# A change to a kernel

A Trainium2 kernel in raw Bass. Each change is traced through the code before it is run; then its result is given, and at the end why.

## The inputs

From the reference program:

~~~python
kernel_name = 'mk_flamingo_gated_d2_seqx_r8_7b5e3c'
~~~

The reference program's inputs, by name, type and shape:

~~~text
x: float32 [128, 64, 128]
ctx_1024: float32 [128, 64, 128]
g_xattn: float32 [2]
g_ffn: float32 [2]
L0_xattn_Wq: float32 [128, 128]
L0_xattn_bq: float32 [128]
L0_xattn_Wk: float32 [128, 128]
L0_xattn_bk: float32 [128]
L0_xattn_Wv: float32 [128, 128]
L0_xattn_bv: float32 [128]
L0_xattn_Wo: float32 [128, 128]
L0_xattn_bo: float32 [128]
L0_ffn_gate_weight: float32 [8, 128]
L0_ffn_W1: float32 [8, 128, 512]
L0_ffn_b1: float32 [8, 512]
L0_ffn_W2: float32 [8, 512, 128]
L0_ffn_b2: float32 [8, 128]
L0_ffn_Ws1: float32 [128, 512]
L0_ffn_bs1: float32 [512]
L0_ffn_Ws2: float32 [512, 128]
L0_ffn_bs2: float32 [128]
L1_xattn_Wq: float32 [128, 128]
L1_xattn_bq: float32 [128]
L1_xattn_Wk: float32 [128, 128]
L1_xattn_bk: float32 [128]
L1_xattn_Wv: float32 [128, 128]
L1_xattn_bv: float32 [128]
L1_xattn_Wo: float32 [128, 128]
L1_xattn_bo: float32 [128]
L1_ffn_gate_weight: float32 [32, 128]
L1_ffn_e_score_correction_bias: float32 [32]
L1_ffn_experts_gate_up: float32 [32, 128, 128]
L1_ffn_experts_down: float32 [32, 128, 64]
L1_ffn_shared_gate_w: float32 [128, 128]
L1_ffn_shared_up_w: float32 [128, 128]
L1_ffn_shared_down_w: float32 [128, 128]
~~~

## The kernel

This version passes the check below. Parts that the changes do not touch are left out, as marked.

~~~python
import concourse.bass as bass
from concourse import mybir
from contextlib import ExitStack
import math
F32 = mybir.dt.float32
F32R = mybir.dt.float32r
F16 = mybir.dt.float16
I32 = mybir.dt.int32
ALU = mybir.AluOpType
ACT = mybir.ActivationFunctionType
AX = mybir.AxisListType
NB, L, D = 128, 64, 128
# ... lines 13 to 23 left out
FC = F0 // 128
WC0 = F0 + FC * D
RC0 = WC0 + FC + 1
# ... lines 27 to 38 left out
w_loaded0 w_loaded1 w0_hi w0_lo w_hi w_lo h_done gelu_done h_hi0 act_hi h_hi1 h_lo0 h_lo1 y_done0 y_done1 y_out0 y_out1
# ... lines 40 to 47 left out
def need(eng, sem, n):
    if isinstance(n, int) and n <= START:
        return
    eng.wait_ge(sem, n)
def group(i):
    return bass.ds(i * TG, TG)
def has(j):
    return not isinstance(j, int) or 0 <= j < G
def attention(nc, sem, P, W, XH, XL, SC, xT, ctxT, scratch, x1_dram):
    with ExitStack() as ctx:
        def sb(name, shape, dt):
            return ctx.enter_context(nc.sbuf_tensor(name, shape, dt))
# ... lines 60 to 108 left out
        def groups(eng, body, ahead=2, before=None):
# ... lines 110 to 114 left out
            with eng.Fori(1, (G - ahead) // 2) as r:
# ... lines 116 to 122 left out
        def _(sp):
# ... lines 124 to 149 left out
            def body(i, p):
# ... lines 151 to 156 left out
                if has(i + 1):
                    if isinstance(i, int) and i == -1:
# ... lines 159 to 167 left out
        def _(pool):
            nc.gpsimd.memset(VH[:], 0.0).then_inc(zeroed, 1)
            nc.gpsimd.memset(VL[:], 0.0).then_inc(zeroed, 1)
            def halves(i, t):
# ... lines 172 to 174 left out
                nc.gpsimd.tensor_tensor(zh[:, b], ES[:, b, :, 0:L // 2], ES[:, b, :, L // 2:L],
                                        ALU.add).then_inc(halved, 1)
# ... lines 177 to 196 left out
        def _(dve):
# ... lines 198 to 213 left out
            def v_evac(j, p):
                dve.wait_ge(v_done, START + j + 1)
                need(dve, v_scaled, START + (TPG * j - TPG))
                nc.vector.tensor_tensor(v32[:, p], BA.rearrange("p (t c) -> p t c", t=TPG),
                                        W["bv0"][:].unsqueeze(1).to_broadcast([128, TPG, 128]),
                                        ALU.add).then_inc(v_out, 1)
# ... lines 220 to 227 left out
            def scale_v(j, p, t):
                b, n = t % 2, TPG * j + t
                dve.wait_ge(halved, START + n + 1)
                nc.vector.tensor_reduce(zz[:, b], zh[:, b], AX.X, ALU.add).then_inc(summed, 1)
# ... lines 232 to 246 left out
            def x1(j, p):
                dve.wait_ge(projected, START + j + 1)
                dve.wait_ge(r_loaded[p], START + 8 * (j - p) + 16)
                nc.vector.scalar_tensor_tensor(out=x1s[:, p, :], in0=BC, scalar=W["bo0"][:, 0:1],
                                               in1=x1s[:, p, :], op0=ALU.add,
                                               op1=ALU.add).then_inc(x1_done, 1)
# ... lines 253 to 295 left out
        def _(act):
# ... lines 297 to 300 left out
            def rstd(j, bank, sq, var, log, rst):
                act.wait_ge(var, START + j + 1)
                nc.scalar.activation(sq[:], bank, ACT.Ln, bias=W["eps"][:, 0:1]).then_inc(log, 1)
# ... lines 304 to 313 left out
            def v_high(j, t):
                b, n = t % 2, TPG * j + t
                act.wait_ge(v_scaled, START + n + 1)
                if isinstance(j, int) and j == 0 and t == 0:
# ... lines 318 to 368 left out
        def _(pe):
# ... lines 370 to 398 left out
                if t == 0:
                    pe.wait_ge(stacked[p], START + STACK // 2 * (i - p) + STACK)
                need(pe, exped16, START + (n - 1))
                for u in range(2):
                    c0 = 128 * t + 64 * u
                    for g in range(QG):
                        last = nc.tensor.matmul(
                            S[b][64 * u:64 * u + 64, g // 2, 256 * (g % 2):256 * (g % 2) + 256],
                            KS[:, p, g, c0:c0 + 64], QM[:, p, g, :, c0:c0 + 64], start=True, stop=True)
                last.then_inc(scored, 1)
            def pv(j, t):
                b, n = t % 2, TPG * j + t
                pe.wait_ge(v_lo, START + 4 * n + 4)
                pe.wait_ge(e_lo, START + n + 1)
                need(pe, o_out, START + n)
                for a in range(2):
                    for h in range(8):
                        for k, (v, e) in enumerate(((VH, EH), (VL, EH), (VH, EL))):
                            last = nc.tensor.matmul(BO[:, 64 * a:64 * a + 64], v[:, b, 8 * a + h, :],
                                                    e[:, b, 8 * a + h, :],
                                                    start=(h == 0 and k == 0), stop=(h == 7 and k == 2))
                last.then_inc(pv_done, 1)
            def project(j):
                pe.wait_ge(o_out, START + TPG * j + TPG)
                pe.wait_ge(k_out, START + (min(j + 3, G) if isinstance(j, int) else j + 3))
                need(pe, logits_out, START + j)
                out = BC.rearrange("p (t u l) -> p u t l", t=TPG, u=2)
                for u in range(2):
                    for a in range(2):
                        last = nc.tensor.matmul(out[:, u], W["wo0"][:, u, a, :], OS[:, :, a, :],
                                                start=(a == 0), stop=(a == 1))
                last.then_inc(projected, 1)
            def logits(j):
                pe.wait_ge(normed2, START + j + 1)
                pe.wait_ge(k_out, START + (min(j + 4, G) if isinstance(j, int) else j + 4))
                for t in range(TPG):
                    last = nc.tensor.matmul(BC[:, E0 * t:E0 * t + E0], xn2[:, 128 * t:128 * t + 128],
                                            W["gw0"][:], start=True, stop=True)
                last.then_inc(routed, 1)
            def body(i, p):
                for t in range(TPG):
                    j, _, tj = back(i, p, t, 2)
                    if has(j):
                        pv(j, tj)
                    if t < TPG - 1 and has(i):
                        score(i, p, t + 1)
                    if t == TPG - 1 and has(i + 1):
                        score(i + 1, 1 - p, 0)
                    if t == 0 and has(i + 1):
                        v_proj(i + 1, 1 - p)
                    if t == 0 and has(i - 2):
                        var_2(i - 2)
                    if t == 1 and has(i + 2):
                        mean_1(i + 2, p)
                    if t == 1 and has(i - 2):
                        logits(i - 2)
                    if t == 2 and has(i - 1):
                        project(i - 1)
                    if t == 2 and has(i + 2):
                        var_1(i + 2)
                    if t == 3 and has(i - 1):
                        mean_2(i - 1, 1 - p)
                    if t == 3 and has(i + 2):
                        q_proj(i + 2)
                        k_proj(i + 2, p)
            groups(pe, body)
def first_ffn(nc, sem, P, W, X, XH, XL, SC, experts, x1_dram, gate_dram):
    with ExitStack() as ctx:
        def sb(name, shape, dt):
            return ctx.enter_context(nc.sbuf_tensor(name, shape, dt))
        WR = sb("WR", [128, 2, RC0], F32)
        WH = sb("WH", [128, 2, WC0], F32R)
        WL = sb("WL", [128, 2, WC0], F32R)
        HS = sb("HS", [128, 2, FC, TG], F32)
        HH = sb("HH", [128, 2, FC, TG], F32R)
        HL = sb("HL", [128, 2, FC, TG], F32R)
        GB = sb("GB", [128, 2, TG], F32)
        YB = sb("YB", [128, 2, TG], F32)
        cmp_ = sb("cmp_", [128, E0 * NT], F32)
        cnt = sb("cnt", [128, 1], F32)
        thr = sb("thr", [128, 1], I32)
        bit = sb("bit", [128, 1], I32)
        trial = sb("trial", [128, 1], I32)
        keep = sb("keep", [128, 1], I32)
        scores_ready = sem("scores_ready")
        x_loaded = sem("x_loaded")
        w_loaded = [sem("w_loaded0"), sem("w_loaded1")]
        w0_hi, w0_lo = sem("w0_hi"), sem("w0_lo")
        w_hi, w_lo = sem("w_hi"), sem("w_lo")
        h_done, gelu_done = sem("h_done"), sem("gelu_done")
        h_hi, h_lo = [sem("h_hi0"), sem("h_hi1")], [sem("h_lo0"), sem("h_lo1")]
        act_hi = sem("act_hi")
        y_done, y_out = [sem("y_done0"), sem("y_done1")], [sem("y_out0"), sem("y_out1")]
        added = [sem("added0"), sem("added1")]
        gates_loaded = [sem("gates_loaded0"), sem("gates_loaded1")]
        counted, totalled, stepped = sem("counted"), sem("totalled"), sem("stepped")
        BT, BY = P[:, 6, 0:1], [P[:, 4, :], P[:, 5, :]]
        NQ = E0 + 1
        HG = G // 2
        flat = SC[:].rearrange("p e j -> p (e j)")
        by_token = SC[:].rearrange("p e j -> p j e")
        peak = cmp_[:, 0:NT]
        with nc.Block() as block:
            @block.vector
            def _(dve):
                nc.vector.tensor_reduce(peak, by_token, AX.X, ALU.max).then_inc(scores_ready, 1)
                dve.wait_ge(scores_ready, START + 1)
                nc.vector.tensor_tensor(SC[:], SC[:], peak.unsqueeze(1).to_broadcast([128, E0, NT]),
                                        ALU.subtract).then_inc(scores_ready, 1)
                dve.wait_ge(scores_ready, START + 3)
                nc.vector.tensor_reduce(peak, by_token, AX.X, ALU.add).then_inc(scores_ready, 1)
                dve.wait_ge(scores_ready, START + 4)
                nc.vector.reciprocal(peak, peak).then_inc(scores_ready, 1)
                dve.wait_ge(scores_ready, START + 5)
                nc.vector.tensor_tensor(SC[:], SC[:], peak.unsqueeze(1).to_broadcast([128, E0, NT]),
                                        ALU.mult).then_inc(scores_ready, 1)
                nc.vector.memset(thr[:], 0).then_inc(scores_ready, 1)
                nc.vector.memset(bit[:], 1 << 29).then_inc(scores_ready, 1)
                nc.vector.memset(trial[:], 1 << 29).then_inc(scores_ready, 1)
            @block.scalar
            def _(act):
                act.wait_ge(scores_ready, START + 2)
                nc.scalar.activation(flat, flat, ACT.Exp).then_inc(scores_ready, 1)
            @block.sync
            def _(sp):
                nc.sync.dma_start(WR[:, 0], experts[0]).then_inc(w_loaded[0], 16)
                nc.sync.dma_start(WR[:, 1], experts[1]).then_inc(w_loaded[1], 16)
                nc.sync.dma_start(X[:], x1_dram).then_inc(x_loaded, 16)
        def w1(pe, q, w, b, u, first=False):
            if not (isinstance(q, int) and q == 0):
                pe.wait_ge(w_lo, START + q)
            for c in range(FC):
                if not first:
                    pe.wait_ge(gelu_done, START + FC * (G * q + b - 1) + c + 1)
                wc = slice(128 * c, 128 * c + 128)
                for k, (a, x) in enumerate(((WH, XH), (WL, XH), (WH, XL))):
                    last = nc.tensor.matmul(P[:, c, :], a[:, w, wc], x[:, group(b)],
                                            start=(k == 0), stop=(k == 2))
                last.then_inc(h_done, 1)
        def total(pe, n):
            pe.wait_ge(counted, START + n + 1)
            nc.tensor.matmul(BT, W["ones"][:], cnt[:], start=True, stop=True).then_inc(totalled, 1)
        def w2(pe, w, u, n):
            need(pe, y_out[u], START + (n))
            for half in range(2):
                pe.wait_ge(h_lo[u], START + 2 * n + half + 1)
                for c in (2 * half, 2 * half + 1):
                    wc = slice(F0 + 128 * c, F0 + 128 * c + 128)
                    for k, (a, h) in enumerate(((WH, HH), (WL, HH), (WH, HL))):
                        last = nc.tensor.matmul(BY[u], a[:, w, wc], h[:, u, c, :],
                                                start=(c == 0 and k == 0), stop=(c == FC - 1 and k == 2))
            last.then_inc(y_done[u], 1)
        def gelus(act, q, w, b, u, n):
            for c in range(FC):
                act.wait_ge(h_done, START + FC * (G * q + b) + c + 1)
                if c % 2 == 0:
                    need(act, h_lo[u], START + (2 * n))
                nc.scalar.activation(HS[:, u, c, :], P[:, c, :], ACT.Gelu_apprx_tanh,
                                     bias=WR[:, w, WC0 + c:WC0 + c + 1]).then_inc(gelu_done, 1)
        def split_half(dve, q, b, u, n, half, n_hi):
            hs = slice(2 * half, 2 * half + 2)
            dve.wait_ge(gelu_done, START + FC * (G * q + b) + 2 * half + 2)
            need(dve, y_done[u], START + n)
            nc.vector.tensor_copy(HH[:, u, hs], HS[:, u, hs]).then_inc(h_hi[u], 1)
            dve.wait_ge(h_hi[u], START + n_hi + 1)
            nc.vector.tensor_tensor(HL[:, u, hs], HS[:, u, hs], HH[:, u, hs].bitcast(F32),
                                    ALU.subtract).then_inc(h_lo[u], 1)
        def split(dve, q, b, u, n):
            for half in range(2):
                split_half(dve, q, b, u, n, half, 2 * n + half - HG)
        def gated(dve, w, u, n, shared):
            dve.wait_ge(y_done[u], START + n + 1)
            need(dve, added[u], START + (n))
            b2 = WR[:, w, WC0 + FC:WC0 + FC + 1]
            if shared:
                nc.vector.tensor_scalar(YB[:, u, :], BY[u], b2, W["gf"][:, 0:1], ALU.add,
                                        ALU.mult).then_inc(y_out[u], 1)
            else:
                dve.wait_ge(gates_loaded[u], START + 16 * (n + 1) - 16 * HG)
                nc.vector.scalar_tensor_tensor(out=YB[:, u, :], in0=BY[u], scalar=b2, in1=GB[:, u, :],
# ... lines 579 to 585 stand in the diff
        def add(pool, b, u, n):
            pool.wait_ge(y_out[u], START + n + 1)
            need(pool, added[1 - u], START + (n + u))
            nc.gpsimd.tensor_tensor(X[:, group(b)], X[:, group(b)], YB[:, u, :],
                                    ALU.add).then_inc(added[u], 1)
        def over_groups(eng, q, ahead, here, last_ahead):
            with eng.Fori(0, HG - 1) as r:
                ahead(2 * r + 1, 1, HG * q + r)
                here(2 * r, 0, HG * q + r)
                ahead(2 * r + 2, 0, HG * q + r + 1)
                here(2 * r + 1, 1, HG * q + r)
            ahead(G - 1, 1, HG * q + HG - 1)
            here(G - 2, 0, HG * q + HG - 1)
            last_ahead()
            here(G - 1, 1, HG * q + HG - 1)
        def over_experts(eng, expert):
            with eng.Fori(0, E0 // 2 - 1) as r:
                expert(2 * r + 1, 1, r, False)
                expert(2 * r + 2, 0, r + 1, False)
            expert(E0 - 1, 1, E0 // 2 - 1, False)
            expert(E0, 0, E0 // 2, True)
        with nc.Block() as block:
            @block.tensor
            def _(pe):
                pe.wait_ge(w0_lo, START + 1)
                w1(pe, 0, 0, 0, 0, first=True)
                def ahead(b, u, n):
                    w1(pe, 0, 0, b, u)
                def here(b, u, n):
                    total(pe, 2 * b)
                    w2(pe, 0, u, n)
                    total(pe, 2 * b + 1)
                over_groups(pe, 0, ahead, here, lambda: w1(pe, 1, 1, 0, 0))
            @block.scalar
            def _(act):
                def gelus_and_high(b, u, n):
                    for c in range(FC):
                        bias = WR[:, 0, WC0 + c:WC0 + c + 1]
                        act.wait_ge(h_done, START + FC * b + c + 1)
                        if c >= FC // 2:
                            need(act, y_done[u], START + n)
                            nc.scalar.activation(HH[:, u, c, :], P[:, c, :], ACT.Gelu_apprx_tanh,
                                                 bias=bias).then_inc(act_hi, 1)
                        if c % 2 == 0:
                            need(act, h_lo[u], START + 2 * n)
                        nc.scalar.activation(HS[:, u, c, :], P[:, c, :], ACT.Gelu_apprx_tanh,
                                             bias=bias).then_inc(gelu_done, 1)
                with act.Fori(0, HG) as r:
                    gelus_and_high(2 * r, 0, r)
                    gelus_and_high(2 * r + 1, 1, r)
            @block.gpsimd
            def _(pool):
                def low(b, u, n):
                    hs = slice(FC // 2, FC)
                    pool.wait_ge(gelu_done, START + FC * b + FC)
                    pool.wait_ge(act_hi, START + 2 * b + 2)
                    pool.wait_ge(h_lo[u], START + 2 * n + 1)
                    nc.gpsimd.tensor_tensor(HL[:, u, hs], HS[:, u, hs], HH[:, u, hs].bitcast(F32),
                                            ALU.subtract).then_inc(h_lo[u], 1)
                split_weights(nc.gpsimd, 1, 1, 0)
                low(0, 0, 0)
                pool.wait_ge(x_loaded, START + 16)
                def ahead(b, u, n):
                    low(b, u, n)
                def here(b, u, n):
                    add(pool, b, u, n)
                over_groups(pool, 0, ahead, here, lambda: None)
            @block.vector
            def _(dve):
                split_weights(nc.vector, 0, 0, 0, w0_hi, w0_lo)
                split_half(dve, 0, 0, 0, 0, 0, 0)
                def count(n):
                    dve.wait_ge(stepped, START + 4 * n)
                    need(dve, totalled, START + (n))
                    nc.vector.tensor_scalar(cmp_[:], flat, trial[:].bitcast(F32), 0.0, ALU.is_ge, ALU.add,
                                            accum_out=cnt[:]).then_inc(counted, 1)
                def step(n):
                    dve.wait_ge(totalled, START + n + 1)
                    nc.vector.scalar_tensor_tensor(out=keep[:], in0=BT, scalar=float(KTOP), in1=bit[:],
                                                   op0=ALU.is_ge, op1=ALU.mult).then_inc(stepped, 1)
# ... lines 666 to 674 left out
                def here(b, u, n):
# ... lines 676 to 679 left out
                    if not (isinstance(b, int) and b == G - 1):
# ... lines 681 to 683 left out
        on = HS[:, 0, 1, :]
        before = HS[:, 0, 2, :]
# ... lines 686 to 693 left out
        with nc.Block() as block:
# ... lines 695 to 703 left out
            def _(dve):
# ... lines 705 to 711 left out
                step(nc.vector.tensor_scalar(above, flat, t32, 0.0, ALU.is_gt, ALU.add, accum_out=cnt[:]))
                dve.wait_ge(gt_sems, START + 1)
                step(nc.vector.tensor_scalar(left[:], BT, -1.0, float(KTOP), ALU.mult, ALU.add))
                dve.wait_ge(gt_sems, START + 2)
                step(nc.vector.tensor_copy(before, P[:, 5, :]))
                step(nc.vector.tensor_tensor_scan(rank, W["one_row"][:], before, 0.0, ALU.mult, ALU.add))
                step(nc.vector.tensor_tensor(rank, rank, before, ALU.subtract))
                step(nc.vector.tensor_tensor(rank, rank, P[:, 4, :], ALU.add))
                step(nc.vector.tensor_scalar(rank, rank, left[:], None, ALU.is_lt))
                step(nc.vector.tensor_tensor(rank, rank, on, ALU.mult))
                step(nc.vector.tensor_tensor(rank, rank, above, ALU.add))
# ... lines 723 to 744 left out
        with nc.Block() as block:
            @block.sync
            def _(sp):
# ... lines 748 to 755 left out
                def weights(q, w):
                    sp.wait_ge(y_out[0], START + HG * (q - 1))
                    sp.wait_ge(y_out[1], START + HG * (q - 1))
                    nc.sync.dma_start(WR[:, w], experts[q]).then_inc(w_loaded[w], 16)
# ... lines 760 to 782 left out
            def _(pool):
                def expert(q, w, kq, last):
                    with pool.Fori(0, HG // 2) as r:
                        add(pool, 2 * r, 0, HG * q + r)
                        add(pool, 2 * r + 1, 1, HG * q + r)
                    if not last:
                        split_weights(nc.gpsimd, q + 1, 1 - w, kq + w)
                    with pool.Fori(HG // 2, HG) as r:
                        add(pool, 2 * r, 0, HG * q + r)
                        add(pool, 2 * r + 1, 1, HG * q + r)
# ... lines 793 to 803 left out
def delay_weights(nc, sem, P, W, X, WFH, WFL, ctxT, ins, we_dram):
    with ExitStack() as ctx:
        def sb(name, shape, dt):
            return ctx.enter_context(nc.sbuf_tensor(name, shape, dt))
# ... lines 808 to 842 left out
        def units(eng, body):
            for i in range(-2, 0):
                body(i, i % 2, i + 2 < NU, i + 1 >= 0, i >= 0)
            with eng.Fori(0, NU // 2 - 1) as r:
# ... lines 847 to 850 left out
        with nc.Block() as block:
# ... lines 852 to 901 left out
            def _(act):
                nc.scalar.preload_act_table_set(TABLES)
                def body(i, p, first, second, last):
                    j, q = i + 1, 1 - p
                    if second:
# ... lines 907 to 910 left out
                        nc.scalar.activation(banked(sq[:, q, :]), banks_var[q], ACT.Ln,
                                             bias=W["eps"][:, 0:1]).then_inc(log, 1)
# ... lines 913 to 918 left out
            def _(dve):
                def body(i, p, first, second, last):
# ... lines 921 to 926 left out
                    if last:
                        dve.wait_ge(c_loaded[p], START + 8 * (i - p) + 16)
                        nc.vector.tensor_reduce(sc[:, bass.ds(i * NBU, NBU)],
                                                cg[:, p, :].rearrange("p (n l) -> p n l", l=L),
                                                AX.X, ALU.add).then_inc(c_summed, 1)
# ... lines 932 to 935 left out
                        nc.vector.tensor_reduce(sx[:, bass.ds(i * NBU, NBU)],
                                                xn[:].rearrange("p (n l) -> p n l", l=L),
                                                AX.X, ALU.add).then_inc(summed, 1)
# ... lines 939 to 948 left out
                step(nc.vector.tensor_tensor(W["bvo1"][:], P[:, 7, 0:1], bo[:], ALU.add))
                step(nc.vector.tensor_scalar(W["bvo1"][:], W["bvo1"][:], W["gx"][:, 1:2], None, ALU.mult))
                dve.wait_ge(multiplied, START + 4)
                step(nc.vector.scalar_tensor_tensor(out=qs[:], in0=bqB[:], scalar=float(L), in1=P[:, 4, 0:128],
                                                    op0=ALU.mult, op1=ALU.add))
                step(nc.vector.scalar_tensor_tensor(out=ks[:], in0=bkB[:], scalar=float(L), in1=P[:, 5, 0:128],
                                                    op0=ALU.mult, op1=ALU.add))
                step(nc.vector.tensor_tensor(qs[:], qs[:], ks[:], ALU.mult))
                step(nc.vector.tensor_reduce(corr[:], qs[:].rearrange("p (h c) -> p c h", h=H), AX.X, ALU.add))
# ... lines 958 to 977 left out
def delays_and_routes(nc, sem, P, W, X, XH, XL, ins, we_dram, c_dram):
    with ExitStack() as ctx:
        def sb(name, shape, dt):
            return ctx.enter_context(nc.sbuf_tensor(name, shape, dt))
# ... lines 982 to 991 left out
        R = {n: sb("r_" + n, [128, TPG, k], F32) for n, k in {
            "exp": E1, "score": E1, "choice": E1, "group": NG1, "top": 8, "above": E1, "on": E1,
            "rank": E1, "count": 1, "pick_g": NG1, "pick_e": E1, "weight": E1, "sum": 1, "comb": E1, "idle": 1}.items()}
# ... lines 995 to 1027 left out
        def groups(eng, body, ahead=4):
            for i in range(-ahead, 2):
                body(i, i % 2)
            with eng.Fori(1, (G - ahead) // 2) as r:
# ... lines 1032 to 1109 left out
        def _(act):
            def body(i, p):
# ... lines 1112 to 1117 left out
                if has(j):
# ... lines 1119 to 1122 left out
                    nc.scalar.activation(sq[:, p, :], banks_var[p], ACT.Ln, bias=W["eps"][:, 0:1]).then_inc(log, 1)
# ... lines 1124 to 1147 left out
        def _(dve):
            def attend(j):
                dve.wait_ge(projected, START + j + 1)
                nc.vector.scalar_tensor_tensor(out=X[:, group(j)], in0=BPR, scalar=W["bvo1"][:, 0:1],
                                               in1=X[:, group(j)], op0=ALU.add, op1=ALU.add).then_inc(x3, 1)
# ... lines 1153 to 1163 left out
            def route(i):
# ... lines 1165 to 1170 left out
                def top_mask(v, n, keep, pick, start):
# ... lines 1172 to 1174 left out
                    nc.vector.memset(R["idle"][:], 0.0)
# ... lines 1176 to 1185 left out
                    nc.vector.tensor_reduce(R["count"][:, :, 0], above, AX.X, ALU.add).then_inc(steps, 1)
                    k[0] += 1
                    step(nc.vector.tensor_tensor_scan(flat["rank"][:, 0:TPG * n],
                                                      start[:].rearrange("p t e -> p (t e)"),
                                                      flat["on"][:, 0:TPG * n], 0.0, ALU.mult, ALU.add))
                    step(nc.vector.tensor_tensor(rank, rank, R["count"][:].to_broadcast([128, TPG, n]), ALU.add))
# ... lines 1192 to 1194 left out
                    step(nc.vector.tensor_tensor(pick[:], rank, above, ALU.add))
                dve.wait_ge(exped, START + i + 1)
                nc.vector.tensor_scalar(flat["score"], flat["exp"], 1.0, None, ALU.add).then_inc(taken, 1)
                dve.wait_ge(taken, START + i + 1)
                step(nc.vector.reciprocal(flat["score"], flat["score"]))
                step(nc.vector.tensor_tensor(R["choice"][:], R["score"][:],
                                             biasB[:].unsqueeze(1).to_broadcast([128, TPG, E1]), ALU.add))
# ... lines 1202 to 1210 left out
                step(nc.vector.tensor_reduce(R["sum"][:, :, 0], R["weight"][:], AX.X, ALU.add))
                step(nc.vector.tensor_scalar(flat["sum"], flat["sum"], 1e-20, None, ALU.add))
# ... lines 1213 to 1229 left out
def second_ffn(nc, sem, P, W, X, XH, XL, WFH, WFL, c_dram, out):
    with ExitStack() as ctx:
        def sb(name, shape, dt):
            return ctx.enter_context(nc.sbuf_tensor(name, shape, dt))
# ... lines 1234 to 1253 left out
        def _(sp):
            c_view = c_dram.rearrange("(k e) t -> k e t", e=2)
            def load(r, b, j):
# ... lines 1257 to 1259 left out
                if done > 0 or not isinstance(r, int):
# ... lines 1261 to 1268 left out
            def body(r):
                for b in range(2):
# ... lines 1271 to 1274 left out
                    elif not isinstance(r, int):
# ... lines 1276 to 1283 left out
        def _(pe):
            def up(r, n):
# ... lines 1286 to 1288 left out
                for bank, col, done, freed in ((BG[s], 0, g_done, silu_done), (BU[s], 128, u_done, gated)):
                    if not (isinstance(r, int) and n < 2 and r == 0):
# ... lines 1291 to 1295 left out
            def down(r, n):
                b, k = pair(n)
                s = n % 2
                if k == 0:
                    need(pe, y_out, START + (2 * r + b - 1)) if not isinstance(r, int) else None
# ... lines 1301 to 1317 left out
        def _(act):
            def body(r):
                for n in range(N2):
                    s = n % 2
                    act.wait_ge(g_done, START + N2 * r + n + 1)
                    if not (isinstance(r, int) and n < 2):
# ... lines 1324 to 1329 left out
        def _(pool):
            def body(r):
                m = 0
                for n in range(N2):
# ... lines 1334 to 1341 left out
                    if not (isinstance(r, int) and n < 2):
# ... lines 1343 to 1349 left out
        def _(dve):
            def gate(r, n):
# ... lines 1352 to 1354 left out
                if not (isinstance(r, int) and n < 2):
                    need(dve, lo, START + (N2 * r + n - 1))
                nc.vector.tensor_tensor(au[:, s, :], sg[:, s, :], BU[s], ALU.mult).then_inc(gated, 1)
            def split(r, n):
# ... lines 1359 to 1366 left out
                if not (isinstance(r, int) and n < 2):
# ... lines 1368 to 1372 left out
            def result(r, b):
# ... lines 1374 to 1376 left out
                nc.vector.scalar_tensor_tensor(out=o32[:, b, :], in0=BY[b], scalar=W["gf"][:, 1:2],
                                               in1=X[:, group(i)], op0=ALU.mult, op1=ALU.add).then_inc(y_out, 1)
            def body(r):
                for n in range(N2):
# ... lines 1381 to 1383 left out
                    if n == LEAD + 1 and not (isinstance(r, int) and r == 0):
# ... lines 1385 to 1392 left out
def shared_constants(nc, semaphores, W, ins):
    def start(eng, k):
        for name in SEMAPHORES[k::5]:
            eng.sem_inc(semaphores[name], START)
    with ExitStack() as ctx:
# ... lines 1398 to 1424 left out
        def _(dve):
# ... lines 1426 to 1430 left out
            nc.vector.memset(W["eps"][:], EPS).then_inc(done, 1)
# ... lines 1432 to 1449 left out
def program(nc, ins, out, stop="all"):
    with ExitStack() as ctx:
# ... lines 1452 to 1454 left out
        def sb(name, shape, dt):
            return ctx.enter_context(nc.sbuf_tensor(name, shape, dt))
        P = ctx.enter_context(nc.psum_tensor("P", [128, 8, TG], F32))
        W = {n: sb("w_" + n, s, F32) for n, s in {
            "wq0": [128, 128], "wk0": [128, 128], "wv0": [128, 128], "wo0": [128, 2, 2, 128],
            "gw0": [128, E0], "bq0": [128, 1], "bk0": [128, 1], "bo0": [128, 1], "bv0": [128, 128],
            "gx": [128, 2], "gf": [128, 2], "mean": [128, 128], "ones": [128, 128], "eps": [128, 1],
# ... lines 1462 to 1550 left out
~~~

## The check

Each version is built for the chip and then run in the instruction-level simulator with its race detector on. The run must end, and the outputs must be finite and agree with the reference within bounds. A version can fail by a data race, a semaphore race, a deadlock, NaN or inf, wrong values, a read of memory that it has not written, or a refusal by the build. The simulator fills memory that was never written with NaN and refuses most reads of bytes that still belong to an earlier tile. The race detector takes semaphore waits and drains, with what follows from them, as order. Queue order serves between TensorE's matmuls and transposes, except in the row-tile case below; on another engine it does not order a compute instruction's write after an earlier compute instruction's read, whatever the distance. It also counts as data races, when nothing orders them, two engines on one PSUM bank and 32-partition quadrant, reads included; two matmuls from different row tiles of one tiling mode into one bank and quadrant; and two Pool instructions in which different Q7 cores both read or both write the same 16 partitions, the cores being counted from each operand's start partition. A wait on an engine's compute instruction covers its earlier compute instructions. Most reads of SBUF or PSUM bytes last written under another tensor's name are refused, padding included.

## Change 1, to the kernel above

~~~diff
--- before.py
+++ after.py
@@ -579,7 +579,7 @@
                                                op0=ALU.add, op1=ALU.mult).then_inc(y_out[u], 1)
         def split_weights(eng, q, w, kq, w_hi=w_hi, w_lo=w_lo):
             eng.wait_ge(w_loaded[w], START + 16 * kq + 16)
-            eng.tensor_copy(WH[:, w], WR[:, w, 0:WC0]).then_inc(w_hi, 1)
+            eng.tensor_tensor(WH[:, w], WR[:, w, 0:WC0], WR[:, w, 0:WC0], ALU.max).then_inc(w_hi, 1)
             eng.wait_ge(w_hi, START + max(q, 1) if isinstance(q, int) else START + q)
             eng.tensor_tensor(WL[:, w], WR[:, w, 0:WC0], WH[:, w].bitcast(F32),
                               ALU.subtract).then_inc(w_lo, 1)
~~~

### Trace

1. The diff has one hunk, inside `split_weights` of `first_ffn`. `eng.tensor_copy(WH[:, w], WR[:, w, 0:WC0])` becomes `eng.tensor_tensor(WH[:, w], WR[:, w, 0:WC0], WR[:, w, 0:WC0], ALU.max)`. It touches SBUF buffers `WH` (F32R) and `WR` (F32), slot `w`, columns 0 to WC0, and the unchanged increment of `w_hi` by 1. No PSUM bank, shape, index or wait changes.

2. Callers: the printed ones are `split_weights(nc.vector, 0, 0, 0, w0_hi, w0_lo)`, `split_weights(nc.gpsimd, 1, 1, 0)` and `split_weights(nc.gpsimd, q + 1, 1 - w, kq + w)`. The new form must therefore be legal on both VectorE and Pool.

3. Shapes. `WH` is [128, 2, WC0] and `WR` is [128, 2, RC0] with RC0 = WC0 + FC + 1. Output and both inputs are each [128, WC0], so they agree. All start at partition 0. Are two SBUF inputs from different quadrants possible? No: both are the same view, so the hang condition, which needs two inputs with different start quadrants, is not met.

4. Legality. Is `tensor_tensor` with F32 inputs and an F32R output accepted? `nc.gpsimd.tensor_tensor(HL[:, u, hs], HS[:, u, hs], HH[:, u, hs].bitcast(F32), ALU.subtract)` writes F32R from F32 on Pool. The `HL` line in `split_half` does it on VectorE, and the very next `WL` line does it on either engine. `ALU.max` is used above in a reduce. The Trainium skill on GPSIMD lists elementwise add, mul and max as work that Pool can do, only about twice as slowly. No operand is in PSUM, so Pool's ban on PSUM does not bite. No accumulator output exists, so a low-precision accumulation check has nothing to examine.

5. Values. max(x, x) = x for each finite x, positive, negative or zero, in fp32. The output is then converted to F32R, as the copy's was. Could the split lose accuracy if that conversion differed? `WL` is computed as `WR - WH.bitcast(F32)` from the bytes actually stored in `WH`. The residual follows the stored high part, so any close rounding still leaves WH + WL near WR. The matmuls `(WH, XH), (WL, XH), (WH, XL)` receive F32R buffers written under F32R output, the same tag of rounding as before.

6. Who wrote the read bytes? `WR[:, 0]` and `WR[:, 1]` are filled by DMAs with `.then_inc(w_loaded[w], 16)`. `split_weights` waits for START + 16·kq + 16: START + 16 for q = 0 and for q = 1. Both operands name the same columns, so the second read lies under the same wait. Column WC0 - 1 is the last one read, below RC0.

7. Overwriting `WH` on Pool, first trip: q + 1 = 2 into slot 0 while expert 1 runs from slot 1. The preceding Pool `add` instructions wait on `y_out`, whose producer `gated` waits on `y_done`, incremented by PE after `w2`. Those orders cover the destination, which is unchanged. A middle q repeats this with slots swapped. The last expert has `last` true and skips the split. The write footprint is that of the copy, so no new write-after-read pair arises.

8. Reload of `WR`. The `weights` DMA for the same slot waits for `y_out` at HG·(q-1); whatever else stands in its neighbourhood is left out. The second operand reads exactly the bytes that the first reads, in an instruction ending with the same `w_hi` increment. `WL`, after it, reads those `WR` bytes again and later, so the copy's reads were never the last ones.

9. Pool cores. Core k handles partitions 16k to 16k + 15 for both inputs and the output. With all starts at 0, no two cores touch one partition group, against the neighbouring `add`, `low` or `WL` instructions.

10. Counts. One `w_hi` or `w0_hi` increment per call remains. For q = 1 the wait is START + 1, for q = 2 START + 2, at q = E0 START + E0; for q = 0 it is START + max(0, 1) on `w0_hi`. Each is met by the instruction immediately before, so neither deadlock nor an early pass appears.

11. Port sharing. A two-input VectorE instruction can block a Pool instruction that reads SBUF, by the Trainium skill on SBUF; that is a delay, with no ordering assumed from speed by the printed waits.

12. Forecast: the riskiest new access is the second read of `WR` beside its DMA. It is closed by `eng.wait_ge(w_loaded[w], START + 16 * kq + 16)` before it and by the later `WL` read after it. The remaining doubt is the Pool's acceptance of max. A pass is expected.

Verdict before the run: it passes the check (chance of passing: 93 in 100).

### Result

The version was refused by the build.

~~~text
AssertionError: tensor_tensor on nc.gpsimd: max with in0 dt.float32, in1 dt.float32 and out dt.float32r has no Pool-engine datapath: with a floating-point out the Pool engine runs only pow, or add, subtract and mult on floating-point inputs (neuron-cc: NCC_IBIR766 "the Pool engine only supports pow/add/subtract/mult for float TensorTensor", or NCC_IXCG966 / NCC_IXCG083 when in0 is a 32- or 64-bit integer); use nc.vector.tensor_tensor
  line 1483, in program: first_ffn(nc, sem, P, W, X, XH, XL, SC, ins["experts0"], x1_dram.ap(), gate_dram.ap())
  line 636, in first_ffn: @block.gpsimd
  line 645, in _: split_weights(nc.gpsimd, 1, 1, 0)
  line 582, in split_weights: eng.tensor_tensor(WH[:, w], WR[:, w, 0:WC0], WR[:, w, 0:WC0], ALU.max).then_inc(w_hi, 1)
~~~

## Trying a fix

The message refuses `ALU.max` in `tensor_tensor` on `nc.gpsimd` with inputs float32, float32 and output float32r: Pool there has only pow, add, subtract and mult. The call chain is line 645, `split_weights(nc.gpsimd, 1, 1, 0)`, into line 582, the changed line. Step 4 took legality from `ALU.subtract` lines, which are allowed, and from max as general elementwise work. The later call with `q + 1` would meet the same refusal; the VectorE call is not named. A repair that keeps one `tensor_tensor` for both engines needs an operation that both accept and that returns `WR` unchanged. Mult by 1.0 does so. `W["ones"]` is F32, starts at partition 0 and is used by `total` to sum `cnt` for comparison with `KTOP`, which requires entries of 1.0. One column of it, broadcast to `WC0`, matches the shape. Mending the helper cures all three printed calls and keeps `tensor_tensor`.

~~~diff
--- before.py
+++ after.py
@@ -580,5 +580,6 @@
         def split_weights(eng, q, w, kq, w_hi=w_hi, w_lo=w_lo):
             eng.wait_ge(w_loaded[w], START + 16 * kq + 16)
-            eng.tensor_tensor(WH[:, w], WR[:, w, 0:WC0], WR[:, w, 0:WC0], ALU.max).then_inc(w_hi, 1)
+            eng.tensor_tensor(WH[:, w], WR[:, w, 0:WC0], W["ones"][:, 0:1].to_broadcast([128, WC0]),
+                              ALU.mult).then_inc(w_hi, 1)
             eng.wait_ge(w_hi, START + max(q, 1) if isinstance(q, int) else START + q)
             eng.tensor_tensor(WL[:, w], WR[:, w, 0:WC0], WH[:, w].bitcast(F32),
~~~

Mult is on the message's list for Pool, and multiplying by 1.0 keeps every finite value before the F32R rounding. `W["ones"]` is already read in this block by PE without a wait, so another read should be ordered after its setup. Counts, waits, space and partitions stay as before. The new risk is the broadcast operand on Pool, whose acceptance no printed Pool line shows; it is small, since its shape matches and it is only read. Chance of passing: 91 in 100.

The patched version passed the check.

The run confirms that the build accepts mult and the broadcast column on Pool, and that outputs agree within bounds; the patched version was not run on a chip. The patch cures the fault. It gives up `ALU.max` and the doubled `WR` operand, on VectorE too, where the message allowed max. The forecast's "without a wait" is false: `total` first has `pe.wait_ge(counted, START + n + 1)`, though no printed wait is for `W["ones"]`. PE's read therefore does not show that a Pool or VectorE read comes after the setup. The lines that fill `W["ones"]` and order that fill before this block are left out, so its value and order rest on the passing run and on its use in `total`. "Cures all three printed calls" is also too wide: the message's rule refuses only the two calls on `nc.gpsimd`, and the VectorE call had no such fault.

## Why change 1 failed

The rule comes from the message: with a floating-point output the Pool engine's `tensor_tensor` runs only pow, or add, subtract and mult on floating-point inputs. The engine, the op and the dtypes decide it together, when the builder creates the instruction; no semaphore or timing is involved.

Before the change a `tensor_copy` stood here, which asks for no two-input op. The other printed Pool `tensor_tensor` lines use `ALU.add` or `ALU.subtract`, both on that list.

On a chip. The build refuses this version, so no program exists and nothing reaches a chip.

The trace in hindsight. Step 4 went wrong. It tested dtypes and memory by the `HL` and `WL` lines, but those are `ALU.subtract`. It supported max on Pool with `ALU.max` "used above in a reduce", and that line is `nc.vector.tensor_reduce`, on another engine. No printed Pool line uses max.

It also cited the Trainium skill on GPSIMD as listing max as work that Pool can do. That entry only advises VectorE for elementwise add, mul and max and calls Pool about twice as slow for two-input work. It is speed guidance and states no legal op set.

Step 2 had rightly found that the form must be legal on both engines, and step 12 named "the Pool's acceptance of max" as the remaining doubt, yet step 4 had already treated it as settled. Listing the ALU op of each printed Pool `tensor_tensor` would have shown only add and subtract as precedent. Steps 3 and 10, on shapes and counts, hold against the printed code.

To carry over. When a change puts a new ALU op into an instruction, check the op together with its dtypes on each engine that runs it; a helper may be called with more than one. On Pool, a `tensor_tensor` with a floating-point output is limited, by the message, to pow, or add, subtract and mult on floating-point inputs.
